# A change to a kernel

A Trainium2 kernel in raw Bass. Each change is traced through the code before it is run; then its result is given, and at the end why.

## The inputs

The reference program's inputs, by name, type and shape:

~~~text
x: float32 [8, 256, 256]
ctx_2048: float32 [8, 64, 256]
mask_BxS2_bk0: bool [8, 64]
L0_attn_A_factors: float32 [5, 2, 2]
L0_attn_W_b_rank: float32 [256, 64]
L0_attn_W_b_state: float32 [64, 32]
L0_attn_W_c_rank: float32 [32, 64]
L0_attn_W_c_model: float32 [64, 256]
L0_attn_D_vec: float32 [256]
L0_ffn_gate_w: float32 [1024, 256]
L0_ffn_gate_b: float32 [1024]
L0_ffn_val_w: float32 [1024, 256]
L0_ffn_val_b: float32 [1024]
L0_ffn_out_w: float32 [256, 1024]
L0_ffn_out_b: float32 [256]
L1_attn_W_in: float32 [256, 768]
L1_attn_b_in: float32 [768]
L1_attn_W_out: float32 [256, 256]
L1_attn_b_out: float32 [256]
L1_xattn_wq: float32 [256, 2048]
L1_xattn_wk: float32 [256, 512]
L1_xattn_wv: float32 [256, 512]
L1_xattn_wo: float32 [2048, 256]
L1_xattn_wk_ctx: float32 [256, 512]
L1_xattn_wv_ctx: float32 [256, 512]
L1_xattn_q_norm_w: float32 [128]
L1_xattn_k_norm_w: float32 [128]
L1_ffn_weight: float32 [256, 256]
L1_ffn_scale: float32 [256]
L1_ffn_expert_masks: float32 [32, 256, 256]
L1_ffn_router_w: float32 [32, 256]
~~~

## The kernel

This version passes the check below. Parts that the changes do not touch are left out, as marked.

~~~python
import numpy as np
import concourse.bass as bass
from concourse import mybir
from contextlib import ExitStack
B, S, D = 8, 256, 256
P = 128
J, C = S // P, D // P
T = 64
R, NS = 64, 32
LV = 5
HID = 1024
HC = HID // P
NH, DH = 16, 16
XH, XG, XD = 16, 4, 128
# ... lines 15 to 18 left out
STARTS = ((0, 128, 256, 448), (0, 256, 512, 832))
# ... lines 20 to 31 left out
MIX, CROSS, FFN, SELF, HYBRID, MOE = range(6)
def decoder_kernel(nc, I, out, rows, results):
    F32, BF, U8, U32 = mybir.dt.float32, mybir.dt.bfloat16, mybir.dt.uint8, mybir.dt.uint32
    ALU, ACT, AX = mybir.AluOpType, mybir.ActivationFunctionType, mybir.AxisListType
    ds = bass.ds
    with ExitStack() as ctx:
# ... lines 38 to 41 left out
        X = sb("X", [P, B, J, D])
        ident = sb("ident", [P, P])
# ... lines 44 to 63 left out
        gam = sb("gam", [P, 3])
# ... lines 65 to 67 left out
        bqk = sb("bqk", [P, 4])
        b_v = sb("b_v", [P, D])
        b_o = sb("b_o", [P, D])
        hmask = sb("hmask", [P, P // DH])
        causal = sb("causal", [P, J, S])
# ... lines 73 to 101 left out
        unmagic = sb("unmagic", [P, 1])
        eCT = sb("eCT", [P, C, T])
        arena = sb("arena", [P, 8448])
        small = sb("small", [P, 512])
        def cut(at, shape, dt=F32, src=arena):
# ... lines 107 to 118 left out
        PS = ctx.enter_context(nc.psum_tensor("PS", [P, 8, 512], F32))
        def bank(n, k=1):
            return PS[:, n:n + k, :].rearrange("p b n -> p (b n)")
# ... lines 122 to 130 left out
        s_x = sem("s_x")
# ... lines 132 to 134 left out
        s_xt = sem("s_xt")
# ... lines 136 to 147 left out
        c_ap, c_q, c_r, c_rs, c_xb = (sem(n) for n in ("c_ap", "c_q", "c_r", "c_rs", "c_xb"))
        c_g, c_v, c_si, c_h, c_s = (sem(n) for n in ("c_g", "c_v", "c_si", "c_h", "c_s"))
        c_hr, c_t, c_ht, c_o, c_y = (sem(n) for n in ("c_hr", "c_t", "c_ht", "c_o", "c_y"))
# ... lines 151 to 188 left out
        def over_parities(eng, body):
            body(0, 0, 2)
            body(1, 1, 2)
            with eng.Fori(0, B // 2 - 2) as n:
                body(2 * n + 2, 0, 2)
                body(2 * n + 3, 1, 2)
            body(B - 2, 0, 1)
            body(B - 1, 1, 0)
# ... lines 197 to 201 left out
        def after(eng, s, value):
            if type(value) is not int or value > 0:
                eng.wait_ge(s, value)
# ... lines 205 to 209 left out
        ternaries = cut(0, (3 * C * HID,), BF, early)
        wstage = EW[:, :, :].rearrange("p e n -> p (e n)").bitcast(F32)[:, 0:3 * C * HID]
        spare = EW[:, :, :].rearrange("p e n -> p (e n)").bitcast(F32)
        mring = cut(0, (4, C * D), F32, spare); ering = cut(2048, (4, C * D), BF, spare)
        experts_dram = results.rearrange("(e p) d -> e p d", p=P).bitcast(BF)
        bSC = cut(5120, (J, T)); bP = cut(5248, (J, T)); bPT = cut(5376, (S,))
        junk = cut(0, (C * HID // B,))
        b_nm = small[:, 0:2]; b_sum = small[:, 2:4]; b_ri = small[:, 4:6]; b_rv = small[:, 6:8]
        cXQ = cut(0, (J, D)); cR = cut(512, (J, P)); cXT = cut(768, (C, S), BF); cRT = cut(1024, (S,), BF)
        cHS = cut(1152, (HID,)); cH = cut(2176, (2, HID)); cHR = cut(4224, (HID,)); cHT = cut(5248, (HC, P), BF)
        c_gx = small[:, 8:10]; c_sx = small[:, 12:14]; c_hm = small[:, 22:23]; c_sh = small[:, 24:26]; c_so = small[:, 26:28]
        c_neg = small[:, 448:450]; c_off = small[:, 450:452]
        c_rb = small[:, 452:456].bitcast(BF)[:, 0:6].rearrange("p (j i) -> p j i", j=J)
        c_r1 = small[:, 456:458]; c_r2 = small[:, 458:460]
        c_cur = small[:, 460:468].rearrange("p (a k) -> p a k", a=2)
        g_row = small[:, 468:500]; g_any = small[:, 500:501]; g_low = small[:, 501:502]; g_last = small[:, 502:503]
        g_half = small[:, 504:506]; g_both = small[:, 506:508]; g_unit = small[:, 508:509]
        dQ = cut(0, (2, 2, S)); dK = cut(1024, (2, 2, 2, S)); dP = cut(3072, (2, 4, 3 * P))
        dV = cut(6400, (2, J, NH, 2 * DH)); dY = cut(6912, (J, D), F32, spare)
        dPT = cut(0, (2, 4, 3 * P), F32, early); dOT = cut(3072, (C, S), F32, early); dR = cut(3584, (S,), F32, early)
        d_ones = cut(7424, (2, 2 * DH), F32, spare); d_mask = cut(7488, (P,), BF, spare)
        d_neg = small[:, 32:48].rearrange("p (a j r) -> p a j r", a=2, j=2)
        d_half = small[:, 48:50]; d_bq = small[:, 50:52]
# ... lines 233 to 237 left out
        eXT = cut(5632, (2, C, T + S), F32, spare)
# ... lines 239 to 243 left out
        eOT = cut(0, (XH, S), F32, early)
        e_ks = small[:, 112:124].rearrange("p (a b) -> p a b", a=3)
        e_kp = small[:, 124:136].rearrange("p (a b) -> p a b", a=3)
        e_rks = small[:, 136:148].rearrange("p (a b) -> p a b", a=3)
        e_q2 = small[:, 148:156].rearrange("p (a b) -> p a b", a=2)
        e_q3 = small[:, 440:448].rearrange("p (a b) -> p a b", a=2)
        e_rqs = small[:, 432:440].rearrange("p (a b) -> p a b", a=2)
        e_max = small[:, 164:168]
        e_neg = small[:, 168:176].rearrange("p (a b) -> p a b", a=2)
        e_sum = small[:, 176:184].rearrange("p (a b) -> p a b", a=2)
        e_inv = small[:, 184:188]
# ... lines 255 to 258 left out
        before = cut(7424, (P,), BF); onesb = cut(7488, (P,), BF)
# ... lines 260 to 265 left out
        f_m8 = small[:, 192:208].rearrange("p (a b) -> p a b", a=2)
        f_i8 = small[:, 208:224].bitcast(U32).rearrange("p (a b) -> p a b", a=2)
        f_if_ = small[:, 224:226]; f_neg = small[:, 226:228]
        f_sm = small[:, 232:248]; f_w = small[:, 248:264]
        f_slot = small[:, 264:280]; f_slotu = small[:, 280:296].bitcast(U32)
        f_tiles = small[0:NE, 296:297]; f_incl = small[0:NE, 297:298]
        f_ex = small[0:1, 304:304 + TILES]; f_exu = small[0:1, 368:368 + TILES].bitcast(U32)
        mark = {}
        @block.vector
        def _(dve):
            count = [0]
            def const(ins, name=None):
                count[0] += 1
                ins.then_inc(s_c, 1)
                dve.wait_ge(s_c, count[0])
                if name:
                    mark[name] = count[0]
            def ln_stats(phase, b):
# ... lines 284 to 288 left out
                if phase == FFN:
                    after(dve, c_ap, b)
                for j in range(J):
                    last = dve.bn_stats(st[:, j, :], tokens(b, j))
# ... lines 293 to 297 left out
            def tokens(b, j):
                return X[:, ds(b, 1), j, :].rearrange("p a d -> p (a d)")
            def batch(b):
                return X[:, ds(b, 1), :, :].rearrange("p a j d -> p (a j) d")
            def ln_apply(phase, b):
# ... lines 303 to 305 left out
                for j in range(J):
                    last = dve.tensor_scalar(XN[:, j, :], tokens(b, j), mv[:, j, 0:1], rstd[:, j:j + 1],
                                             ALU.subtract, ALU.mult)
                last.then_inc(s_xn, 1)
            def prepare(b, par):
                dve.wait_ge(c_ap, b + 1)
                dve.tensor_reduce(c_gx, XN[:, :, :], AX.X, ALU.max, apply_absolute_value=True).then_inc(c_q, 1)
                dve.wait_ge(c_q, 3 * b + 1)
                dve.tensor_scalar(c_gx, c_gx, 1e-5, 1.0 / 127, ALU.max, ALU.mult).then_inc(c_q, 1)
                dve.wait_ge(c_q, 3 * b + 2)
                dve.wait_ge(s_xn, FFN * B + b)
                dve.wait_ge(c_r, b + 1)
                for k in range(2):
                    dve.tensor_scalar(c_cur[:, par, 2 * k:2 * k + 2], c_gx, gam[:, k:k + 1], None, ALU.mult)
                dve.reciprocal(c_sx, c_gx).then_inc(c_q, 1)
            def bias_rows():
# ... lines 322 to 325 left out
                dve.tensor_reduce(g_any, g_row[:, 0:9], AX.X, ALU.add)
                dve.tensor_reduce(g_low, g_row[:, 3:9], AX.X, ALU.add, negate=True)
                dve.tensor_reduce(g_last, g_row[:, 6:9], AX.X, ALU.add, negate=True)
                const(dve.tensor_reduce(g_unit, g_both, AX.X, ALU.add))
                const(dve.tensor_scalar(biasF, biasF, g_unit, None, ALU.mult))
                const(dve.tensor_copy(biasV, biasF))
                const(dve.scalar_tensor_tensor(biasF, biasV, g_low, biasF, ALU.mult, ALU.add))
                const(dve.tensor_copy(biasV, biasF))
                const(dve.scalar_tensor_tensor(biasF, biasV, g_last, biasF, ALU.mult, ALU.add))
                const(dve.tensor_scalar(biasB, biasF, g_any, None, ALU.mult), "bias")
            def ternary(dst, src, scale):
                const(dve.tensor_scalar(src, src, scale, MAGIC, ALU.mult, ALU.add))
# ... lines 338 to 340 left out
            const(dve.tensor_copy(identb[:, :], ident[:, :]), "identb")
            for lv in range(LV):
                v = [fly[:, k, :].rearrange("r (a i c) -> r a i c", i=2, c=2 ** (LV - 1 - lv))
                     for k in (lv % 2, (lv + 1) % 2)]
                for o in range(2):
                    f = 4 * lv + o
                    const(dve.tensor_scalar(v[1][:, :, o, :], v[0][:, :, 0, :], factors[:, f:f + 1], None, ALU.mult))
                    const(dve.scalar_tensor_tensor(v[1][:, :, o, :], v[0][:, :, 1, :], factors[:, f + 2:f + 3],
                                                   v[1][:, :, o, :], ALU.mult, ALU.add), "fly")
# ... lines 350 to 355 left out
            for c in range(C):
                const(dve.tensor_copy(mix[:, c, :], PS[:, 3 + c, 0:D]))
                const(dve.scalar_tensor_tensor(mix[:, c, c * P:(c + 1) * P], ident[:, :], dvec[:, c:c + 1],
                                               PS[:, 3 + c, c * P:(c + 1) * P], ALU.mult, ALU.add), "mix")
# ... lines 360 to 362 left out
            const(dve.tensor_reduce(valid[:, :], mask[:, :, :], AX.X, ALU.max))
            def mixer(b, nxt):
# ... lines 365 to 367 left out
                dve.tensor_tensor(batch(b), batch(b), bank(1).rearrange("p (j d) -> p j d", j=J), ALU.add)\
# ... lines 369 to 371 left out
            const(dve.tensor_reduce(wsum[:, :], wpart[:, :, :], AX.X, ALU.add), "wsum")
            dve.wait_ge(s_ps, 1)
            const(dve.tensor_scalar(gam[:, :], PS[:, 7, 0:3], 1.0 / (D * HID), 1e-5, ALU.mult, ALU.max))
            const(dve.reciprocal(rgam[:, :], gam[:, :]))
            def clip(b, k):
# ... lines 377 to 380 left out
                dve.tensor_scalar(w, w, -1.0, MAGIC, ALU.max, ALU.add).then_inc(s_clip, 1)
            def read_out(b):
                dve.wait_ge(b_o2, b + 1)
                dve.tensor_tensor(batch(b), batch(b), bank(3).rearrange("p (j d) -> p j d", j=J), ALU.add)\
                    .then_inc(s_x, 1)
            def cross(b):
                last = type(b) is int and b == B - 1
# ... lines 388 to 390 left out
                dve.scalar_tensor_tensor(bSC, PS[:, 1, 0:J * T].rearrange("p (j t) -> p j t", j=J),
                                         1.0 / 16, bc(mbias[:, ds(b, 1), :], [P, J, T]),
                                         ALU.mult, ALU.add).then_inc(b_c, 1)
                dve.wait_ge(b_c, b + 1)
                dve.tensor_reduce(b_nm, bSC, AX.X, ALU.max, negate=True).then_inc(b_m, 1)
                if type(b) is not int or b > 0:
                    read_out(b - 1)
                if not last:
                    ln_stats(*((FFN, 0) if type(b) is int and b == B - 2 else (CROSS, b + 2)))
# ... lines 400 to 417 left out
            ln_stats(FFN, 1)
            read_out(B - 1)
            def widen(b, j, par):
                u = J * b + j
                dve.wait_ge(c_si, u + 1)
                dve.wait_ge(c_v, u + 1)
                after(dve, c_hr, u - 1)
                dve.scalar_tensor_tensor(cH[:, j, :], bank(3, 2), c_cur[:, par, 2 + j:3 + j], cHS, ALU.mult, ALU.mult)\
                    .then_inc(c_h, 1)
            def step_size(b, j):
                u = J * b + j
                dve.wait_ge(c_h, u + 1)
                dve.tensor_reduce(c_hm, cH[:, j, :], AX.X, ALU.max, apply_absolute_value=True).then_inc(c_s, 1)
                dve.wait_ge(c_s, 3 * u + 1)
                dve.tensor_scalar(c_hm, c_hm, 1e-5, 1.0 / 127, ALU.max, ALU.mult).then_inc(c_s, 1)
                dve.wait_ge(c_s, 3 * u + 2)
                dve.tensor_scalar(c_so[:, j:j + 1], c_hm, gam[:, 2:3], None, ALU.mult)
                dve.reciprocal(c_sh[:, j:j + 1], c_hm).then_inc(c_s, 1)
            def narrow(b, j, at=7):
                u = J * b + j
                dve.wait_ge(c_o, u + 1)
                dve.wait_ge(c_xb, b + 1)
                dve.scalar_tensor_tensor(tokens(b, j), PS[:, at, 0:D], c_so[:, j:j + 1], tokens(b, j), ALU.mult, ALU.add)\
                    .then_inc(s_x if j else c_y, 1)
            def ffn(b, par, left):
                for j in range(J):
                    widen(b, j, par)
                    step_size(b, j)
                    if j == 0 and left == 2:
# ... lines 447 to 467 stand in the diff
                    for m in range(2):
                        last = dve.tensor_scalar(dK[:, par, e, m, :], PS[:, 7, m * S:(m + 1) * S],
                                                 bqk[:, 2 + m:3 + m], d_half[:, e:e + 1], ALU.add, ALU.mult)
                last.then_inc(d_k, 1)
            def self_values(b, par):
                dve.wait_ge(d_pl, b + 1)
                src = bank(7).rearrange("p (j h e d) -> p j h e d", j=J, e=2, d=DH)
                dst = dV[:, par].rearrange("p j (h e) (f d) -> p j h e f d", e=2, f=2)
                bias = b_v[:, :].rearrange("p (h e d) -> p h e d", e=2, d=DH)
                for e in range(2):
                    last = dve.tensor_tensor(dst[:, :, :, e, e, :], src[:, :, :, e, :],
                                             bc(bias[:, :, e, :].unsqueeze(1), [P, J, NH // 2, DH]), ALU.add)
                last.then_inc(d_vv, 1)
            def self_normalise(b, m):
                dve.wait_ge(d_pv, 4 * b + 2 * m + 2)
                after(dve, d_o, 2 * b + m)
                dve.reciprocal(dR, PS[:, 6, S:2 * S]).then_inc(d_r, 1)
                dve.wait_ge(d_r, 2 * b + m + 1)
                after(dve, d_y, b)
                dve.tensor_tensor(dOT[:, m, :], PS[:, 6, 0:S], dR, ALU.mult).then_inc(d_o, 1)
            def self_finish(b):
                dve.wait_ge(d_y, b + 1)
                dve.wait_ge(s_x, SELF * B + b)
                dve.tensor_tensor(dY, bank(7).rearrange("p (j d) -> p j d", j=J),
                                  bc(b_o[:, :].unsqueeze(1), [P, J, D]), ALU.add).then_inc(d_yb, 1)
                dve.wait_ge(d_yb, b + 1)
                dve.tensor_tensor(batch(b), batch(b), dY, ALU.add).then_inc(s_x, 1)
# ... lines 495 to 499 left out
            def square_key(b, k):
                n = P if k else T
                dve.wait_ge(e_sq, 3 * b + k + 1)
                dve.tensor_reduce(e_ks[0:n, k, :], eKF[0:n, k, :].rearrange("p (g d) -> p g d", g=XG),
                                  AX.X, ALU.add).then_inc(e_ssq, 1)
            def turn_key(b, k):
# ... lines 506 to 512 left out
                else:
# ... lines 514 to 522 left out
                    dve.tensor_tensor(eKF[:, k, :], eKF[:, k, :], eKB[:, k - 1, :], ALU.add).then_inc(e_ka, 1)
# ... lines 524 to 534 left out
            def self_attention(b, par, nxt):
                former = type(b) is not int or b > 0
                more = nxt[0] == SELF
                for i in range(4):
# ... lines 539 to 543 left out
                    for j, (at, n) in enumerate(((0, P), (P, 2 * P))):
                        last = dve.tensor_reduce(d_neg[:, i % 2, j, :], PS[:, 0:4, at:at + n], AX.X, ALU.max,
# ... lines 546 to 558 left out
                        self_finish(b - 1)
                    if i >= 1 or former:
                        self_turned(u - 1, (i - 1) % 4)
                    if i == 3 and not former:
                        tables()
                    if i == 3 and not more:
                        for k in range(3):
# ... lines 566 to 574 stand in the diff
            self_turned(4 * B - 1, 3)
            self_normalise(B - 1, 1)
            self_finish(B - 1)
            def rotate_query(v, i):
                j = i // XG
                dve.wait_ge(e_qs, v + 1)
                after(dve, e_qt, v - 1)
# ... lines 582 to 590 left out
            def finish_query(v, i):
                dve.wait_ge(e_qa, v + 1)
                dve.tensor_tensor(eQA[:, i % 2, :], eQA[:, i % 2, :], eQB[:, i % 2, :], ALU.add).then_inc(e_qb, 1)
# ... lines 594 to 600 left out
            def masked_max(v, i, tiles):
# ... lines 602 to 604 left out
                for t in tiles:
# ... lines 606 to 608 left out
                    dve.tensor_tensor_reduce(probs(i, t), PS[:, 3 + t % 2, 0:n], kmask[:, end - n:end],
                                             1.0, LOWEST, ALU.add, ALU.max, e_max[:, t:t + 1]).then_inc(e_mx, 1)
# ... lines 611 to 629 left out
            def hybrid_finish(b, j):
                dve.wait_ge(e_y, J * b + j + 1)
                dve.tensor_tensor(tokens(b, j), tokens(b, j), PS[:, 2, 0:D], ALU.add)\
                    .then_inc(s_x if j else e_yf, 1)
            def hybrid(b, par, nxt):
                former = type(b) is not int or b > 0
# ... lines 636 to 764 left out
        def _(sp):
            sp.dma_start(X[:, :, :, :], I["x"].rearrange("b (j p) d -> p b j d", p=P)).then_inc(s_lx, 16)
# ... lines 767 to 787 left out
            sp.dma_start(bqk[:, :], I["bqk"]).then_inc(s_l3, 16)
            sp.dma_start(b_v[:, :], I["b_v"].partition_broadcast(P)).then_inc(s_l3, 16)
            sp.dma_start(b_o[:, :], I["b_o"].partition_broadcast(P)).then_inc(s_l3, 16)
            sp.dma_start(hmask[:, :], I["hmask"]).then_inc(s_l3, 16)
            sp.dma_start(causal[:, :, :], I["causal"]).then_inc(s_l3, 16)
# ... lines 793 to 830 left out
            with sp.Fori(0, B) as b:
                sp.wait_ge(s_x, MOE * B + b + 1)
                sp.dma_start(out[ds(b, 1)].rearrange("a (j p) d -> p (a j) d", p=P),
                             X[:, ds(b, 1), :, :].rearrange("p a j d -> p (a j) d")).then_inc(s_out, 16)
            sp.wait_ge(s_out, 16 * B)
        @block.gpsimd
        def _(pool):
# ... lines 838 to 840 left out
            pool.memset(unmagic[:, :], -MAGIC).then_inc(s_pc, 1)
# ... lines 842 to 844 left out
            def rstds(phase, b):
                n = phase * B + b
                held(pool, s_mv, n + 1)
                pool.tensor_scalar(ve[:, :], mv[:, :, 1], LN_EPS, None, ALU.add).then_inc(s_ve, 1)
# ... lines 849 to 853 left out
            def offsets(b):
                pool.tensor_scalar(c_neg, mv[:, :, 0], -1.0, None, ALU.mult).then_inc(c_rs, 1)
                pool.wait_ge(c_rs, 6 * b + 1)
                pool.wait_ge(s_rs, FFN * B + b + 1)
                pool.tensor_tensor(c_off, c_neg, rstd[:, :], ALU.mult).then_inc(c_rs, 1)
            def scale_rows(b):
                held(pool, c_q, 3 * b + 3)
                pool.tensor_copy(c_rb[:, :, 0], c_sx).then_inc(c_rs, 1)
                pool.wait_ge(c_rs, 6 * b + 3)
                pool.tensor_tensor(c_r1, c_sx, c_rb[:, :, 0], ALU.subtract).then_inc(c_rs, 1)
# ... lines 864 to 874 left out
            def out_bias(b):
                pool.wait_ge(c_ap, b + 1)
                pool.tensor_tensor(X[:, ds(b, 1), :, :].rearrange("p a j d -> p (a j) d"),
                                   X[:, ds(b, 1), :, :].rearrange("p a j d -> p (a j) d"),
                                   bc(ffo_b[:, :].unsqueeze(1), [P, J, D]), ALU.add).then_inc(c_xb, 1)
            def ffn(b, par, left):
# ... lines 881 to 889 left out
            pool.memset(cR, 0.0).then_inc(c_r, 1)
# ... lines 891 to 922 left out
            def key_scales(b, k):
                n = P if k else T
                held(pool, e_ssq, 3 * b + k + 1)
                pool.tensor_scalar(e_kp[0:n, k, :], e_ks[0:n, k, :], RMS_EPS * XD, None, ALU.add).then_inc(e_ve, 1)
                pool.wait_ge(e_ve, 3 * b + k + 1)
                pool.tensor_tensor(e_rks[0:n, k, :], e_kp[0:n, k, :], halves[0:n, 0:XG], ALU.pow).then_inc(e_rk, 1)
            def query_scales(v, i):
                after(pool, e_qf, v - 1)
                held(pool, e_qs, v + 1)
                pool.tensor_scalar(e_q3[:, i % 2, :], e_q2[:, i % 2, :], RMS_EPS * XD, None, ALU.add).then_inc(e_qv, 1)
# ... lines 933 to 981 left out
        def _(act):
            def turned_copy(b, par, at):
                act.wait_ge(s_xtp, HYBRID * B + b + 1)
                src = bank(at).rearrange("p (c s) -> p c s", c=C)
                act.activation(eXT[:, par, :, T:T + S], src, ACT.Copy)
                act.activation(eXT[:, par, :, 0:T], src[:, :, S - T:S], ACT.Copy).then_inc(s_xt, 1)
            def xt_copy(nxt, used=(), at=0):
# ... lines 989 to 992 left out
                act.activation(XT[:, :, :].rearrange("p c s -> p (c s)"), bank(at), ACT.Copy).then_inc(s_xt, 1)
# ... lines 994 to 1003 left out
            def applied(b):
                act.wait_ge(s_rs, FFN * B + b + 1)
                act.wait_ge(c_rs, 6 * b + 2)
                act.wait_ge(s_xtp, FFN * B)
                act.wait_ge(s_xn, FFN * B + b)
                for j in range(J):
                    last = act.activation(XN[:, j, :], X[:, ds(b, 1), j, :].rearrange("p a d -> p (a d)"), ACT.Identity,
                                          bias=c_off[:, j:j + 1], scale=rstd[:, j:j + 1])
                last.then_inc(c_ap, 1)
            def rounded(b):
                act.wait_ge(c_q, 3 * b + 3)
                after(act, s_xtp, FFN * B + b)
                act.wait_ge(c_ap, b + 1)
                for j in range(J):
                    last = act.activation(cXQ[:, j, :], XN[:, j, :], ACT.Identity, bias=magic[:, 0:1],
                                          scale=c_sx[:, j:j + 1])
                last.then_inc(s_xn, 1)
# ... lines 1021 to 1028 stand in the diff
                    at = ds(C * HID * k + C * HID // B * b, C * HID // B)
                    act.wait_ge(s_clip, 2 * n + 2)
                    act.activation(ternaries[:, at], wstage[:, at], ACT.Identity, bias=unmagic[:, 0:1])\
                        .then_inc(s_tern, 1)
                if nxt[0] != CROSS:
                    applied(0)
                act.wait_ge(b_m, b + 1)
                act.wait_ge(b_t, b)
                for j in range(J):
                    last = act.activation(bP[:, j, :], bSC[:, j, :], ACT.Exp, bias=b_nm[:, j:j + 1],
# ... lines 1039 to 1046 left out
                act.activation(bPT[0:T, :], PS[0:T, 2, 0:S], ACT.Copy).then_inc(b_tc, 1)
# ... lines 1048 to 1050 left out
            def evict(b, j):
                u = J * b + j
                act.wait_ge(c_t, u + 1)
                after(act, c_o, u)
                act.activation(cHT.rearrange("p a b -> p (a b)"), bank(5, 2), ACT.Identity, bias=unmagic[:, 0:1])\
                    .then_inc(c_ht, 1)
            def gated(b, j, par):
                u = J * b + j
                act.wait_ge(c_g, u + 1)
                act.wait_ge(c_q, 3 * b + 3)
                after(act, c_h, u)
                act.activation(cHS, bank(1, 2), ACT.Silu, scale=c_cur[:, par, j:j + 1]).then_inc(c_si, 1)
            def quantised(b, j):
                u = J * b + j
                act.wait_ge(c_s, 3 * u + 3)
                after(act, c_t, u)
# ... lines 1067 to 1087 stand in the diff
            applied(1)
            gated(0, 0, 0)
            over_parities(act, ffn)
            evict(B - 1, 1)
            act.wait_ge(s_l3, 16 * 7)
            def self_queries(b, par):
                act.wait_ge(d_pq, b + 1)
                for m in range(2):
                    last = act.activation(dQ[:, par, m, :], PS[:, 7, m * S:(m + 1) * S], ACT.Identity,
                                          bias=d_bq[:, m:m + 1], scale=0.25)
                last.then_inc(d_q, 1)
            def self_turned(u, i):
                for r in (0, 1):
                    act.wait_ge(d_t, 4 * u + r + 1)
                    after(act, d_pv, u - 1)
                    act.activation(dPT[:, i % 2, r, :], PS[:, 4 + r, 0:3 * P], ACT.Copy).then_inc(d_pt, 1)
            def raw_keys(b, k, at=2):
# ... lines 1105 to 1107 left out
                act.activation(eKR[0:n, k, :], PS[0:n, at, :], ACT.Copy).then_inc(e_kr, 1)
            def turned_keys(b, par, k, at=2):
# ... lines 1110 to 1112 left out
                act.activation(eKT[:, par, :, start:start + n],
                               PS[:, at, 0:XG * n].rearrange("p (g n) -> p g n", g=XG), ACT.Copy).then_inc(e_kc, 1)
            def context(b):
                after(act, e_v, 3 * b)
                act.activation(eCT[:, :, :], ctxT[:, :, ds(b, 1), :].rearrange("p c a t -> p c (a t)"), ACT.Copy)\
                    .then_inc(e_ct, 1)
            def self_attention(b, par, nxt):
                former = type(b) is not int or b > 0
                more = nxt[0] == SELF
                for i in range(4):
# ... lines 1123 to 1134 left out
                    for r in range(4):
                        act.activation(dP[:, i % 2, r, 0:P], PS[:, r, 0:P], ACT.Exp, bias=d_neg[:, i % 2, 0, r:r + 1])
                        act.activation(dP[:, i % 2, r, P:3 * P], PS[:, r, P:3 * P], ACT.Exp,
                                       bias=d_neg[:, i % 2, 1, r:r + 1]).then_inc(d_e, 1)
# ... lines 1139 to 1156 left out
            def turned_query(v):
                act.wait_ge(e_qt, v + 1)
                after(act, e_s, GH * v)
                act.activation(eQT.rearrange("p (t h q) -> p h t q", t=4, h=GH),
                               PS[:, 2, :].rearrange("p (h t q) -> p h t q", t=4, h=GH), ACT.Copy).then_inc(e_qc, 1)
            def exps(v, i):
# ... lines 1163 to 1165 left out
                for t in range(GH):
                    tile = eP[:, i % 4, STARTS[j][t]:STARTS[j][t] + WIDTHS[j][t]]
                    last = act.activation(tile, tile, ACT.Exp, bias=e_neg[:, i % 2, t:t + 1],
                                          accum_out=e_sum[:, i % 2, t:t + 1])
                last.then_inc(e_e, 1)
            def turned_probs(v):
                act.wait_ge(e_t, v + 1)
                after(act, e_pv, v)
                act.activation(ePT[:, 0:512], PS[:, 5, :], ACT.Copy).then_inc(e_pta, 1)
            def outputs(b, i):
# ... lines 1176 to 1179 left out
                act.activation(eOT[:, GH * g:GH * g + GH, j * P:(j + 1) * P].rearrange("p h (t q) -> p h t q", t=4),
                               PS[:, 0, :].rearrange("p (t h q) -> p h t q", t=4, h=GH), ACT.Copy).then_inc(e_oc, 1)
            def values(b, par, k):
                act.wait_ge(e_v, 3 * b + k + 1)
                if k == 0:
                    act.activation(eVC[par][0:T, :], PS[0:T, 2, :], ACT.Copy)
                    act.activation(eVA[par][T:P, :], PS[T:P, 2, :], ACT.Copy).then_inc(e_vr, 1)
                elif k == 1:
                    act.activation(eVB[par], PS[:, 2, :], ACT.Copy).then_inc(e_vr, 1)
                else:
                    act.activation(eVA[par][0:T, :], PS[0:T, 2, :], ACT.Copy).then_inc(e_vr, 1)
            def hybrid(b, par, nxt):
                former = type(b) is not int or b > 0
                more = nxt[0] == HYBRID
                for i in range(8):
# ... lines 1195 to 1219 left out
                    elif former:
# ... lines 1221 to 1242 left out
            def keep(b):
                act.wait_ge(s_xn, MOE * B + b + 1)
                act.activation(fROW[:, ds(J * b, J), :], XN[:, :, :], ACT.Copy).then_inc(f_row, 1)
            def route(b, nxt):
# ... lines 1247 to 1250 left out
                for j in range(J):
                    last = act.activation(fE[:, j, :], fLG[:, j, :], ACT.Exp, bias=f_neg[:, j:j + 1],
# ... lines 1253 to 1261 left out
            def parts(n):
                for k in range(RING):
# ... lines 1264 to 1266 left out
                    act.activation(sXH[:, k].rearrange("p t n -> p (t n)"), bank(k), ACT.Copy).then_inc(f_xh, 1)
                    act.wait_ge(f_r1, u + 1)
                    act.activation(sXM[:, k].rearrange("p t n -> p (t n)"), sR[:, k, :], ACT.Copy).then_inc(f_xm, 1)
                    if k >= 3:
                        store(k - 3, u - 3)
                    elif type(n) is not int or n > 0:
# ... lines 1273 to 1277 left out
        def _(pe):
            def product(dst, lhs, rhs, first=True, last=True):
                return pe.matmul(dst, lhs, rhs, start=first, stop=last)
            def xt_turn(phase, b, to=0):
                n = phase * B + b
                pe.wait_ge(s_xn, n + 1)
                pe.wait_ge(s_xt, n)
                for c in range(C):
                    for j in range(J):
                        at = c * S + j * P
                        last = pe.transpose(PS[:, to, at:at + P], XN[:, j, c * P:(c + 1) * P], ident[:, :])
                last.then_inc(s_xtp, 1)
            def level_turn(b):
# ... lines 1291 to 1303 stand in the diff
            product(PS[0:NS, 2, 0:D], wcrT[:, :], wcm[:, :]).then_inc(s_pp, 1)
            pe.wait_ge(s_c, mark["folds"])
            for c in range(C):
                last = product(PS[:, 3 + c, 0:D], b_fold[:, c * P:(c + 1) * P], c_fold[:, :])
            last.then_inc(s_pp, 1)
            xt_turn(MIX, 0)
            pe.wait_ge(s_c, mark["mix"])
            def mixer(b, nxt):
                pe.wait_ge(s_xt, b + 1)
# ... lines 1313 to 1322 left out
            def cross_scores(b):
                pe.wait_ge(s_xt, CROSS * B + b + 1)
# ... lines 1325 to 1330 left out
            def cross(b, nxt):
# ... lines 1332 to 1335 left out
                for j in range(J):
                    last = pe.transpose(PS[0:T, 2, j * P:(j + 1) * P], bP[:, j, :], ident[:, :])
# ... lines 1338 to 1349 left out
            def project(b, part, done):
                pe.wait_ge(s_xt, SELF * B + b + 1)
                for m in range(2):
                    for c in range(C):
                        last = product(PS[:, 7, m * S:(m + 1) * S], w_in[:, c, (2 * part + m) * P:(2 * part + m + 1) * P],
                                       XT[:, c, :], c == 0, c == C - 1)
                last.then_inc(done, 1)
            def project_values(b):
                pe.wait_ge(s_xt, SELF * B + b + 1)
# ... lines 1359 to 1363 left out
            def widen(first, weights, group, j):
                for n in range(2):
                    for c in range(C):
                        product(PS[:, first + n, :], cXT[:, c, j * P:(j + 1) * P], weights[:, c, 512 * n:512 * n + 512],
                                c == 0, False)
                for n in range(2):
                    rows = slice(32 * (group + n), 32 * (group + n) + 32)
                    last = product(PS[:, first + n, :], cRT[rows, j * P:(j + 1) * P], biasB[rows, :], False, True)
                return last
            def gate(b, j):
                u = J * b + j
                pe.wait_ge(s_xt, FFN * B + b + 1)
                after(pe, c_si, u)
                widen(1, gateT, 0, j).then_inc(c_g, 1)
            def value(b, j):
# ... lines 1379 to 1398 stand in the diff
                last.then_inc(c_o, 1)
            def ffn(b, par, left):
                for j in range(J):
                    if j == 0:
# ... lines 1403 to 1419 stand in the diff
            pe.wait_ge(s_x, FFN * B)
            value(0, 0)
            over_parities(pe, ffn)
            xt_turn(SELF, 0)
            pe.wait_ge(c_si, J * B)
            down(B - 1, 1, 1)
            pe.wait_ge(s_l3, 16 * 7)
            project(0, 0, d_pq)
            pe.wait_ge(d_q, 1)
            project(0, 1, d_pk)
            def project_out(b):
                pe.wait_ge(d_o, 2 * b + 2)
                for j in range(J):
                    for c in range(C):
                        last = product(PS[:, 7, j * D:(j + 1) * D], dOT[:, c, j * P:(j + 1) * P], w_out[:, c, :],
                                       c == 0, c == C - 1)
                last.then_inc(d_y, 1)
            def keys(b, par, k, at=2):
                n = P if k else T
                if k:
                    pe.wait_ge(s_xt, HYBRID * B + b + 1)
                else:
                    pe.wait_ge(e_ct, b + 1)
                for c in range(C):
                    last = product(PS[0:n, at, :], eXT[:, par, c, T + (k - 1) * P:T + k * P] if k else eCT[:, c, :],
                                   (wk if k else wkc)[:, c, :], c == 0, c == C - 1)
                last.then_inc(e_k, 1)
            def turn_keys(b, k, at=2):
                n = P if k else T
                held(pe, e_kf, 3 * b + k + 1)
                for g in range(XG):
                    last = pe.transpose(PS[:, at, g * n:(g + 1) * n], eKF[0:n, k, g * XD:(g + 1) * XD], ident[0:n, 0:n])
                last.then_inc(e_kt, 1)
            def self_scores(b, i, par):
# ... lines 1454 to 1458 left out
                for at, n, j in ((0, P, 0), (P, 2 * P, 1)):
                    for r in range(4):
                        rows = slice(2 * DH * r, 2 * DH * (r + 1))
                        product(PS[:, r, at:at + n], dQ[rows, par, m, j * P:(j + 1) * P], dK[rows, par, e, m, 0:n],
                                j == 0, False)
                for r in range(4):
                    last = product(PS[:, r, :].rearrange("p (j n) -> p j n", j=2)[:, :, 0:P], identb[:, :],
                                   bc(d_mask.unsqueeze(1), [P, 2, P]), False, True)
                last.then_inc(d_s, 1)
            def self_turn(u, i, r):
# ... lines 1469 to 1473 left out
                for k in range(3):
                    last = pe.transpose(PS[:, 4 + r % 2, k * P:(k + 1) * P], dP[:, i % 2, r, k * P:(k + 1) * P], ident[:, :])
                last.then_inc(d_t, 1)
            def self_outputs(b, i, par):
# ... lines 1478 to 1484 left out
                for summed in range(2):
                    for k in range(2):
                        for r in range(4):
                            weights = d_ones[:, e, :] if summed else dV[:, par, k, 8 * m + 2 * r + e, :]
                            last = product(PS[2 * DH * r:2 * DH * (r + 1), 6, summed * S + k * P:(summed + 1) * S], weights,
                                           dPT[:, i % 2, r, 2 * P * k:2 * P + P * k], e + k + summed == 0, e + k + summed == 3)
                last.then_inc(d_pv, 1)
            def self_attention(b, par, nxt):
                former = type(b) is not int or b > 0
                more = nxt[0] == SELF
                for i in range(4):
# ... lines 1496 to 1523 left out
                    if i == 1 and not more:
                        pe.wait_ge(s_xt, HYBRID * B + 1)
# ... lines 1526 to 1573 left out
            def turn_probs(v, i):
                j = i // XG
                pe.wait_ge(e_p, v + 1)
                for t in range(GH):
                    at = STARTS[j][t]
# ... lines 1579 to 1583 left out
            def outputs(v, i, par):
                j, g = i // XG, i % XG
                at = slice(g * XD, (g + 1) * XD)
# ... lines 1587 to 1590 left out
                if j == 0:
                    product(PS[:, 0, 256:512], eVB[par][0:T, at], ePT[0:T, 768:1024], False, True).then_inc(e_pv, 1)
                    return
                product(PS[:, 0, :], eVB[par][:, at], ePT[:, 512:1024], False, False)
                product(PS[:, 0, 256:512], eVC[par][0:T, at], ePT[0:T, 1024:1280], False, True).then_inc(e_pv, 1)
            def hybrid(b, par, nxt):
                former = type(b) is not int or b > 0
                more = nxt[0] == HYBRID
                for i in range(8):
# ... lines 1600 to 1641 left out
                    if further[2]:
# ... lines 1643 to 1650 left out
                        if i == 2 and not more:
                            pe.wait_ge(s_xt, MOE * B + 1)
# ... lines 1653 to 1682 left out
            def route(b, nxt):
                pe.wait_ge(s_xt, MOE * B + b + 1)
# ... lines 1685 to 1776 left out
        "causal": tiled(tri), "kmask": tiled(kmask),
# ... lines 1778 to 1789 left out
~~~

## The check

Each version is built for the chip and then run in the instruction-level simulator with its race detector on. The run must end, and the outputs must be finite and agree with the reference within bounds. A version can fail by a data race, a semaphore race, a deadlock, NaN or inf, wrong values, a read of memory that it has not written, or a refusal by the build. The simulator fills memory that was never written with NaN and refuses most reads of bytes that still belong to an earlier tile.

## Change 1, to the kernel above

~~~diff
--- before.py
+++ after.py
@@ -447,21 +447,23 @@
                         ln_stats(FFN, b + 2)
                     if j == 0 and left == 0:
                         ln_stats(SELF, 0)
-                    if j == 1:
-                        narrow(b, 0)
-                    elif type(b) is not int or b > 0:
-                        narrow(b - 1, 1)
+                    if type(b) is not int or b > 0:
+                        narrow(b - 1, j)
                     if j == 1 and left == 2:
                         prepare(b + 2, par)
                     if j == 1 and left == 0:
                         ln_apply(SELF, 0)
             prepare(1, 1)
-            over_parities(dve, ffn)
-            narrow(B - 1, J - 1, 1)
             dve.wait_ge(s_l5, 64)
             ternary(ew[:, :, :], ew[:, :, :], 2.0)
             mark["ew"] = count[0]
             dve.wait_ge(s_l3, 16 * 7)
+            const(dve.tensor_reduce(d_half, hmask[:, :].rearrange("p (a e) -> p e a", e=2), AX.X, ALU.add))
+            const(dve.tensor_scalar(d_bq, bqk[:, 0:2], 0.25, None, ALU.mult))
+            const(dve.tensor_copy(d_mask, causal[:, 0, 0:P]), "self")
+            over_parities(dve, ffn)
+            narrow(B - 1, 0)
+            narrow(B - 1, 1, 1)
             def self_keys(b, par):
                 dve.wait_ge(d_pk, b + 1)
                 for e in range(2):
@@ -566,9 +568,6 @@
                             square_key(0, k)
                         for k in range(3):
                             turn_key(0, k)
-            const(dve.tensor_reduce(d_half, hmask[:, :].rearrange("p (a e) -> p e a", e=2), AX.X, ALU.add))
-            const(dve.tensor_scalar(d_bq, bqk[:, 0:2], 0.25, None, ALU.mult))
-            const(dve.tensor_copy(d_mask, causal[:, 0, 0:P]), "self")
             self_keys(0, 0)
             over_pairs(dve, SELF, self_attention)
             self_normalise(B - 1, 0)
@@ -1021,8 +1020,8 @@
             def levels(b):
                 act.wait_ge(s_xtp, FFN * B + b + 1)
                 after(act, c_v, 2 * b)
-                act.activation(cXT.rearrange("p c s -> p (c s)"), bank(5), ACT.Identity, bias=unmagic[:, 0:1])
-                act.activation(cRT, PS[:, 6, 0:S], ACT.Copy).then_inc(s_xt, 1)
+                act.activation(cXT.rearrange("p c s -> p (c s)"), bank(0), ACT.Identity, bias=unmagic[:, 0:1])
+                act.activation(cRT, PS[:, 7, D:D + S], ACT.Copy).then_inc(s_xt, 1)
             def cross(b, nxt):
                 def ready(k):
                     n = 3 * b + k
@@ -1067,21 +1066,21 @@
                 act.activation(cHR, cH[:, j, :], ACT.Identity, bias=magic[:, 0:1], scale=c_sh[:, j:j + 1]).then_inc(c_hr, 1)
             def ffn(b, par, left):
                 for j in range(J):
-                    if j == 1:
-                        evict(b, 0)
-                    elif type(b) is not int or b > 0:
-                        evict(b - 1, 1)
                     if j == 0 and left > 0:
                         rounded(b + 1)
                     if j == 0:
                         gated(b, 1, par)
                     elif left > 0:
                         gated(b + 1, 0, 1 - par)
-                    if j == 0 and left > 0:
-                        levels(b + 1)
                     if j == 1 and left == 2:
                         applied(b + 2)
                     quantised(b, j)
+                    if j == 1:
+                        evict(b, 0)
+                    elif type(b) is not int or b > 0:
+                        evict(b - 1, 1)
+                    if j == 0 and left > 0:
+                        levels(b + 1)
                     if j == 1 and left == 0:
                         xt_copy((SELF, 0))
             levels(0)
@@ -1291,13 +1290,13 @@
                 pe.wait_ge(s_xn, FFN * B + b + 1)
                 pe.wait_ge(c_r, b + 2)
                 pe.wait_ge(s_xt, FFN * B + b)
-                after(pe, c_ht, 2 * b - 2)
-                for j in range(J):
-                    pe.transpose(PS[:, 6, j * P:(j + 1) * P], cR[:, j, :], ident[:, :])
+                after(pe, c_y, b - 1)
+                for j in range(J):
+                    pe.transpose(PS[:, 7, D + j * P:D + (j + 1) * P], cR[:, j, :], ident[:, :])
                 for c in range(C):
                     for j in range(J):
                         at = c * S + j * P
-                        last = pe.transpose(PS[:, 5, at:at + P], cXQ[:, j, c * P:(c + 1) * P], ident[:, :])
+                        last = pe.transpose(PS[:, 0, at:at + P], cXQ[:, j, c * P:(c + 1) * P], ident[:, :])
                 last.then_inc(s_xtp, 1)
             pe.wait_ge(s_c, mark["fly"])
             product(PS[0:NS, 1, 0:D], fly[:, LV % 2, :], wbrT[:, :])
@@ -1379,20 +1378,19 @@
                 u = J * b + j
                 after(pe, c_h, u)
                 widen(3, valT, 2, j).then_inc(c_v, 1)
-            def turn(b, j, mixed):
+            def turn(b, j):
                 u = J * b + j
                 after(pe, c_ht, u)
-                if mixed:
-                    pe.wait_ge(s_xt, FFN * B + b + 2)
                 pe.wait_ge(c_hr, u + 1)
                 for m in range(HC):
                     last = pe.transpose(PS[:, 5 + m // 4, m % 4 * P:m % 4 * P + P], cHR[:, m * P:(m + 1) * P], ident[:, :])
                 last.then_inc(c_t, 1)
             def down(b, j, at=7):
                 pe.wait_ge(c_ht, J * b + j + 1)
-                if j == 1:
+                if at == 7 and j == 1:
                     pe.wait_ge(c_y, b + 1)
-                elif type(b) is not int or b > 0:
+                    pe.wait_ge(s_xt, FFN * B + b + 3)
+                elif at == 7 and (type(b) is not int or b > 0):
                     pe.wait_ge(s_x, FFN * B + b)
                 for m in range(HC):
                     last = product(PS[:, at, 0:D], cHT[:, m, :], outT[:, m, :], m == 0, m == HC - 1)
@@ -1403,17 +1401,17 @@
                         gate(b, 1)
                     elif left > 0:
                         gate(b + 1, 0)
-                    if j == 1:
-                        down(b, 0)
-                    elif type(b) is not int or b > 0:
-                        down(b - 1, 1)
                     if j == 0:
                         value(b, 1)
                     elif left > 0:
                         value(b + 1, 0)
                     if j == 0 and left > 0:
                         level_turn(b + 1)
-                    turn(b, j, j == 0 and left > 0)
+                    turn(b, j)
+                    if j == 1:
+                        down(b, 0)
+                    elif type(b) is not int or b > 0:
+                        down(b - 1, 1)
             pe.wait_ge(s_tern, 3 * B)
             pe.wait_ge(s_c, mark["bias"])
             gate(0, 0)
~~~

### Trace

1. Hunks in order.
   - DVE `ffn`: `narrow(b, 0)`/`narrow(b - 1, 1)` become `narrow(b - 1, j)`, so both halves of a batch lag by one batch. The `s_l5` and `s_l3` waits, `ternary(ew…)` and the three "self" consts move ahead of `over_parities(dve, ffn)`. The tail becomes `narrow(B - 1, 0)` and `narrow(B - 1, 1, 1)`.
   - Second DVE hunk: the consts leave their old place.
   - ACT `levels`: reads bank 0 and `PS[:, 7, D:D + S]` instead of banks 5 and 6.
   - ACT `ffn`: `evict` and `levels` move after `quantised`.
   - PE `level_turn`: writes bank 0 and the upper half of bank 7; `after(pe, c_ht, 2 * b - 2)` becomes `after(pe, c_y, b - 1)`.
   - PE `turn`: drops its `s_xt` wait.
   - PE `down`: gains `pe.wait_ge(s_xt, FFN * B + b + 3)` for at=7, j=1; at=1 takes neither the `c_y` nor the `s_x` wait.
   - PE `ffn`: `down` moves after `turn`.

2. Moved consts. `d_half` is small[48:50], `d_bq` is small[50:52], and `d_mask` is EW at 7488 in F32 units. `wstage` covers EW[0:6144], so `d_mask` lies outside it. `hmask`, `bqk` and `causal` arrive under `s_l3`, whose wait also moved ahead of the consts. Whether the `s_l3` and `s_l5` loads are held on SP behind FFN progress lies in lines left out, so nothing is concluded there.

3. Bank 7 is now shared by `down` (0:256) and `level_turn` (256:512). Two engines in one bank and quadrant collide even at disjoint columns, as the Trainium skill's PSUM page states. Can `level_turn(b+1)` write while `narrow` reads? In `ffn(b)`, the last `down` before it on PE is `down(b-1,0)`. Its reader `narrow(b-1,0)` raises `c_y` to b, and `level_turn(b+1)` waits `c_y >= b`. The earlier reader `narrow(b-2,1)` precedes it, since `down(b-1,0)` waited `s_x >= FFN*B + b-1`. Ordered.

4. Can `down(b-1,1)` write bank 7 while ACT's `levels(b+1)` reads it? `levels(b+1)` raises `s_xt` to 16+b+2 (FFN*B = 16). `down(b-1,1)` waits 16+(b-1)+3 = 16+b+2. This matches exactly, so the wait is what guards the bank for ordinary trips.

5. Bank 0: `level_turn(b+1)` waits `s_xt >= 16+b+1`, which is `levels(b)` finished reading. Ordered. Banks 5 and 6 now serve only `turn`/`evict` within the FFN, and `turn` keeps `after(pe, c_ht, u)`, so dropping the `mixed` wait loses nothing there.

6. First trip, `ffn(0, 0, 2)`, PE: gate(0,1), value(0,1), level_turn(1), turn(0,0); no down, as b is 0. Then gate(1,0), value(1,0), turn(0,1), down(0,0), which waits `c_ht >= 1`. ACT reaches evict(0,0) in its j=1 after quantised(0,1); `turn(0,1)` needs `c_ht >= 1` and `c_hr >= 2`, both supplied by ACT without anything later from PE. It moves.

7. Middle trip, b=3, j=0.
   - PE level_turn(4) needs `c_y >= 3`: DVE narrow(2,0), after step_size(3,0), with `c_o >= 5` from down(2,0) in the trip before.
   - turn(3,0) needs `c_ht >= 6` from evict(2,1), and `c_hr >= 7` from quantised(3,0), which ACT issues before that evict. evict(2,1) needs `c_t >= 6` and `c_o >= 5`, both done.
   - down(2,1) needs `s_xt >= 21`; levels(4) makes 16+5 = 21. levels(4) needs level_turn(4), and `c_v >= 8` from value(3,1), which is ahead in PE order. It moves.
   - j=1: down(3,0) waits `s_x >= 19` from narrow(2,1), which follows down(2,1). It moves.

8. Last trip, `body(B - 1, 1, 0)`: ffn(7, 1, 0). Since left is 0, PE skips level_turn and ACT skips levels. PE at j=0 issues gate(7,1), value(7,1), turn(7,0), then `down(6, 1)` with at=7. Its new wait is `FFN * B + b + 3` = 16+6+3 = 25. Who brings `s_xt` to 25? levels(0) through levels(7) bring it from 16 to 24. This base agrees with `gate`, which waits `FFN * B + b + 1`, and with `project`, which waits `SELF * B + b + 1`, giving 25 for batch 0 of SELF. So the 25th count is `xt_copy((SELF, 0))`, the first SELF copy.

9. Can that copy come without `down(6,1)`? ACT issues it at the end of ffn(7) under `if j == 1 and left == 0`. It copies what PE's `xt_turn(SELF, 0)` writes, and that line stands after `over_parities(pe, ffn)`, behind down(6,1) on the same queue. Its own waits are in lines left out, so is there a route independent of them? ACT runs `evict(7, 0)` just before it, with `after(act, c_o, u)` and u = 14. `c_o` reaches 14 only when down(6,1) (u = 13) completes. So ACT cannot reach xt_copy until down(6,1) has run, and down(6,1) cannot run until xt_copy has incremented. The cycle closes on printed lines alone.

10. Other engines: DVE stops at narrow(6,1), which waits `c_o >= 14`. No other `s_xt` increment is reachable; `turned_copy` belongs to HYBRID. Nothing clears `s_xt` on the printed lines.

11. Final call `down(B - 1, 1, 1)`: at=1 skips the guards, and bank 1 is covered by `pe.wait_ge(c_si, J * B)`. It is never reached.

12. Ranking: the bank sharing, though the riskiest idea, is ordered on every trip walked. The wait of 25 in ffn(7) cannot be met on any schedule: PE waits for ACT's SELF copy, and ACT waits for PE's down(6,1). The forecast is a hang at the end of the FFN phase.

Verdict before the run: it deadlocks (chance of passing: 3 in 100).

### Result

The version failed with a data race.

~~~text
RaceCondition: Single-core race (core 0)
READ(small) without proper synchronization with prior op WRITE(small) which is DVE instruction #303, but this READ is only synchronized with DVE instructions through #302.
Prior Instruction I-561 : DVE TensorScalarPtr wait:S[c_s]>=11 out=[dt.float32@small_set+27:[[512, 128], [1, 1]]] in=[dt.float32@small_set+22:[[512, 128], [1, 1]], dt.float32@gam_set+2:[[3, 128], [1, 1]]] op0=AluOpType.mult reverse0=False op1=AluOpType.bypass reverse1=False apply_transpose=False is_tensor_scalar_addr=False is_scalar_tensor_tensor=False is_tensor_tensor_scan=False negate_second_output=False 
Current Instruction I-565 : DVE TensorScalarPtr wait:S[c_xb]>=1 out=[dt.float32@X_set+256:[[4096, 128], [1, 256]]] in=[dt.float32@PS_set+3584:[[4096, 128], [1, 256]], dt.float32@small_set+27:[[512, 128], [1, 1]], dt.float32@X_set+256:[[4096, 128], [1, 256]]] op0=AluOpType.mult reverse0=False op1=AluOpType.add reverse1=False apply_transpose=False is_tensor_scalar_addr=False is_scalar_tensor_tensor=True is_tensor_tensor_scan=False negate_second_output=False  update:S[s_x]++1
~~~

## Trying a fix

I-561 waits `c_s` >= 11 = 3u+2, so u = 3: `step_size(1, 1)` writing small+27, column 1 of `c_so`. I-565 waits `c_xb` >= 1 and updates X+256: `narrow(0, 1)`. The changed line `narrow(b - 1, j)` follows `step_size(b, j)`, although `c_so` has only one column per j. The read is therefore unsynchronised and takes batch 1's scale for batch 0; j = 0 has the same slip. A repair must read before the overwrite; hoisting `narrow` needs no new columns of `small`. Two faults stand behind it: steps 8 and 9's unreachable `s_xt` count in `down(6, 1)`, and the final `down` no longer waiting on `c_y`, which leaves `project(0, 0, d_pq)` free to overwrite bank 7 while `narrow(7, 0)` reads it.

~~~diff
--- before.py
+++ after.py
@@ -443,4 +443,6 @@
                 for j in range(J):
                     widen(b, j, par)
+                    if type(b) is not int or b > 0:
+                        narrow(b - 1, j)
                     step_size(b, j)
                     if j == 0 and left == 2:
@@ -448,6 +450,4 @@
                     if j == 0 and left == 0:
                         ln_stats(SELF, 0)
-                    if type(b) is not int or b > 0:
-                        narrow(b - 1, j)
                     if j == 1 and left == 2:
                         prepare(b + 2, par)
@@ -1390,5 +1390,5 @@
                 if at == 7 and j == 1:
                     pe.wait_ge(c_y, b + 1)
-                    pe.wait_ge(s_xt, FFN * B + b + 3)
+                    pe.wait_ge(s_xt, FFN * B + (B if type(b) is int and b == B - 2 else b + 3))
                 elif at == 7 and (type(b) is not int or b > 0):
                     pe.wait_ge(s_x, FFN * B + b)
@@ -1423,4 +1423,5 @@
             down(B - 1, 1, 1)
             pe.wait_ge(s_l3, 16 * 7)
+            pe.wait_ge(c_y, B)
             project(0, 0, d_pq)
             pe.wait_ge(d_q, 1)
~~~

Each `narrow(b - 1, j)` now reads the old scale, ordered through `c_o`, and the `c_s` waits order the overwrite after it. Its `down` needs at most `step_size(b, 0)`, already issued, so no cycle appears. `down(6, 1)` waits for 24, which `levels(7)` supplies, and `c_y` reaches 8 from `narrow(7, 0)`. The remaining risk is a left-out guard that relied on banks 5 and 6 or on the old position of `narrow`; passing is likelier than not. Chance of passing: 77 in 100.

The patched version passed the check.

The pass confirms the three mends together, not on a chip: no race on `c_so`, no hang at `down(6, 1)`. None was tested alone, and no run showed the hang or the bank 7 race. The patch cures the fault and keeps the one-batch lag. It gives up an overlap: `step_size(b, j)` now queues behind the `c_o` wait of `narrow(b - 1, j)`. A batch-parity axis on `c_so` would be another place.

## Why change 1 failed

A one-column operand lives until its producer's next write, so every read of the old value must be ordered before that write; the code and the message decide this. Before the change `narrow(b - 1, 1)` preceded `step_size(b, 1)`, and semaphores through `c_o` ordered write and read. A chip is harmed: the overwrite comes first in program order, and the `reciprocal` behind it makes the new, wrong scale the likely one read (not run). A wait for the count of that `reciprocal` on `c_s` would order the read, but after the wrong write.

The trace in hindsight. No step visited `c_so`. Step 7 wrote "narrow(2,0), after step_size(3,0)" and followed semaphores only, as if the scale still belonged to batch 2; `c_so = small[:, 26:28]` shows no batch parity.

The hang of steps 8 to 10 recounts correctly from the code, but it lies in `ffn(7)`, so the failing run stopped before it. Step 12 called the hang certain and missed the earlier race.

Step 11 is true of bank 1 but stops too early: the skipped `c_y` wait had also kept `project(0, 0, d_pq)` off bank 7 while `narrow(7, 0)` reads it. The patched version supplies it as `pe.wait_ge(c_y, B)`.

To carry over. When a change delays a consumer by one iteration, check each small per-iteration operand it reads, not only its PSUM banks and semaphores: the producer's next write to the same column must come after the delayed read, or the operand needs another copy.
